# Reordering of the layernorm, transpose and router phases across ScalarE, VectorE and TensorE, with a new SBUF place for the split queries

A Trainium2 kernel in raw Bass, reviewed for correctness before it was run.

## The reference

~~~python
import numpy as np
import jax
import jax.numpy as jnp
def _softmax(x, axis=-1):
    return jax.nn.softmax(x, axis=axis)
def _gelu(x):
    return jax.nn.gelu(x, approximate=True)
def _silu(x):
    return jax.nn.silu(x)
def _sigmoid(x):
    return jax.nn.sigmoid(x)
def _layernorm(x, axis=-1, eps=1e-05):
    m = jnp.mean(x, axis=axis, keepdims=True)
    v = jnp.var(x, axis=axis, keepdims=True)
    return (x - m) / jnp.sqrt(v + eps)
def _scatter_add(tgt, idx, src, axis=0):
    return tgt.at[idx].add(src)
def _segment_sum(src, seg, n):
    return jax.ops.segment_sum(src, seg, n)
kernel_name = 'mk_perceiver_d1_seqx_r2_55089e'
def setup_inputs(seed: int=0):
    np.random.seed(seed)
    _w = jnp.asarray
    def _rec_inputs():
        import jax
        import jax.numpy as jnp
        _rk = jax.random.key(seed)
        x = 7.22e-05 + 1 * jax.random.normal(jax.random.fold_in(_rk, 1), (1, 512, 512), jnp.float32)
        _lenS = 512 - jax.random.randint(jax.random.fold_in(_rk, 7), (1,), 0, max(1, 512 // 4) + 1, jnp.int32)
        _lenS2 = 8192 - jax.random.randint(jax.random.fold_in(_rk, 8), (1,), 0, max(1, 8192 // 4) + 1, jnp.int32)
        _ctx_1024P = jax.random.normal(jax.random.fold_in(_rk, 11), (1, 16, 512), jnp.float32)
        _ctx_1024c = jax.random.dirichlet(jax.random.fold_in(_rk, 511), 0.3 * jnp.ones((16,), jnp.float32), (1, 8192))
        _ctx_1024t = jnp.einsum('bsk,bkd->bsd', _ctx_1024c, _ctx_1024P)
        _ctx_1024t = _ctx_1024t * jax.lax.rsqrt(jnp.mean(jnp.square(_ctx_1024t)) + 1e-12) * 0.953939
        ctx_1024 = 4.13588e-05 + 0.999923 * (_ctx_1024t + 0.3 * jax.random.normal(jax.random.fold_in(_rk, 611), (1, 8192, 512), jnp.float32))
        return (x, ctx_1024)
    x, ctx_1024 = _rec_inputs()
    def _L0_xattn_setup():
        import jax, jax.numpy as jnp
        import numpy as np
        D_MODEL = 512
        NHEAD = 16
        key = jax.random.key(seed)
        ks = jax.random.split(key, 11)
        B, S, D = (4, 1024, D_MODEL)
        scale = 1.0 / np.sqrt(D)
        inp = {'q': jax.random.normal(ks[0], (B, S, D), jnp.float32), 'k': jax.random.normal(ks[1], (B, S, D), jnp.float32), 'v': jax.random.normal(ks[2], (B, S, D), jnp.float32), 'Wq': jax.random.normal(ks[3], (D, D), jnp.float32) * scale, 'bq': jnp.zeros((D,), jnp.float32), 'Wk': jax.random.normal(ks[4], (D, D), jnp.float32) * scale, 'bk': jnp.zeros((D,), jnp.float32), 'Wv': jax.random.normal(ks[5], (D, D), jnp.float32) * scale, 'bv': jnp.zeros((D,), jnp.float32), 'Wo': jax.random.normal(ks[6], (D, D), jnp.float32) * scale, 'bo': jnp.zeros((D,), jnp.float32)}
        return inp
    _L0_xattn_all = _L0_xattn_setup()
    _L0_xattn_in = {k: v for k, v in _L0_xattn_all.items() if k in ('Wq', 'bq', 'Wk', 'bk', 'Wv', 'bv', 'Wo', 'bo')}
    del _L0_xattn_all
    def _L0_attn_setup():
        import jax, jax.numpy as jnp
        import numpy as np
        DIM = 512
        HEADS = 16
        DHEAD = DIM // HEADS
        EPS_NORM = 1e-06
        EPS_DEN = 1e-06
        def rmsnorm(x, w):
            xf = x.astype(jnp.float32)
            return (w * xf * jax.lax.rsqrt(jnp.mean(xf * xf, axis=-1, keepdims=True) + EPS_NORM)).astype(x.dtype)
        key = jax.random.key(seed)
        ks = jax.random.split(key, 6)
        b, n = (4, 2048)
        x = jax.random.normal(ks[0], (b, n, DIM), dtype=jnp.float32)
        W_qkv = jax.random.normal(ks[1], (DIM, 3 * DIM), dtype=jnp.float32) * DIM ** (-0.5)
        qn_w = jnp.ones((DIM,), dtype=jnp.float32)
        kn_w = jnp.ones((DIM,), dtype=jnp.float32)
        W_out = jax.random.normal(ks[2], (DIM, DIM), dtype=jnp.float32) * DIM ** (-0.5)
        b_out = jnp.zeros((DIM,), dtype=jnp.float32)
        return {'x': x, 'W_qkv': W_qkv, 'qn_w': qn_w, 'kn_w': kn_w, 'W_out': W_out, 'b_out': b_out}
    _L0_attn_all = _L0_attn_setup()
    _L0_attn_in = {k: v for k, v in _L0_attn_all.items() if k in ('W_qkv', 'qn_w', 'kn_w', 'W_out', 'b_out')}
    del _L0_attn_all
    def _L0_ffn_setup():
        import jax, jax.numpy as jnp
        import numpy as np
        from jax import lax
        H = 512
        E = 8
        E_MLP = E - 4
        TOP_K = 2
        I = 256
        KC = 4
        SHARED_SCALE = 1.0
        key = jax.random.key(seed)
        ks = jax.random.split(key, 8)
        B, S = (4, 2048)
        s_h = 1.0 / np.sqrt(H)
        s_i = 1.0 / np.sqrt(I)
        return {'hidden_states': jax.random.normal(ks[0], (B, S, H), dtype=jnp.float32), 'Wr': jax.random.normal(ks[1], (H, E), dtype=jnp.float32) * s_h, 'router_bias': jnp.zeros((E,), dtype=jnp.float32), 'Wg': jax.random.normal(ks[2], (E_MLP, H, I), dtype=jnp.float32) * s_h, 'Wu': jax.random.normal(ks[3], (E_MLP, H, I), dtype=jnp.float32) * s_h, 'Wd': jax.random.normal(ks[4], (E_MLP, I, H), dtype=jnp.float32) * s_i, 'conv_w': jax.random.normal(ks[5], (KC, 1, H), dtype=jnp.float32) * (1.0 / np.sqrt(KC)), 'conv_b': jnp.zeros((H,), dtype=jnp.float32)}
    _L0_ffn_all = _L0_ffn_setup()
    _L0_ffn_in = {k: v for k, v in _L0_ffn_all.items() if k in ('Wr', 'router_bias', 'Wg', 'Wu', 'Wd', 'conv_w', 'conv_b')}
    del _L0_ffn_all
    return {'x': x, 'ctx_1024': ctx_1024, 'L0_xattn_Wq': _L0_xattn_in['Wq'], 'L0_xattn_bq': _L0_xattn_in['bq'], 'L0_xattn_Wk': _L0_xattn_in['Wk'], 'L0_xattn_bk': _L0_xattn_in['bk'], 'L0_xattn_Wv': _L0_xattn_in['Wv'], 'L0_xattn_bv': _L0_xattn_in['bv'], 'L0_xattn_Wo': _L0_xattn_in['Wo'], 'L0_xattn_bo': _L0_xattn_in['bo'], 'L0_attn_W_qkv': _L0_attn_in['W_qkv'], 'L0_attn_qn_w': _L0_attn_in['qn_w'], 'L0_attn_kn_w': _L0_attn_in['kn_w'], 'L0_attn_W_out': _L0_attn_in['W_out'], 'L0_attn_b_out': _L0_attn_in['b_out'], 'L0_ffn_Wr': _L0_ffn_in['Wr'], 'L0_ffn_router_bias': _L0_ffn_in['router_bias'], 'L0_ffn_Wg': _L0_ffn_in['Wg'], 'L0_ffn_Wu': _L0_ffn_in['Wu'], 'L0_ffn_Wd': _L0_ffn_in['Wd'], 'L0_ffn_conv_w': _L0_ffn_in['conv_w'], 'L0_ffn_conv_b': _L0_ffn_in['conv_b']}
def reference(x, ctx_1024, L0_xattn_Wq, L0_xattn_bq, L0_xattn_Wk, L0_xattn_bk, L0_xattn_Wv, L0_xattn_bv, L0_xattn_Wo, L0_xattn_bo, L0_attn_W_qkv, L0_attn_qn_w, L0_attn_kn_w, L0_attn_W_out, L0_attn_b_out, L0_ffn_Wr, L0_ffn_router_bias, L0_ffn_Wg, L0_ffn_Wu, L0_ffn_Wd, L0_ffn_conv_w, L0_ffn_conv_b):
    import jax
    import jax.numpy as jnp
    def _L0_xattn_ref(q, k, v, Wq, bq, Wk, bk, Wv, bv, Wo, bo):
        import jax, jax.numpy as jnp
        import numpy as np
        D_MODEL = 512
        NHEAD = 16
        qp = jnp.einsum('bsd,ed->bse', q, Wq) + bq
        kp = jnp.einsum('bsd,ed->bse', k, Wk) + bk
        vp = jnp.einsum('bsd,ed->bse', v, Wv) + bv
        scale = 1.0 / np.sqrt(D_MODEL / NHEAD)
        scores = jnp.einsum('bqd,bkd->bqk', qp, kp) * scale
        attn = jax.nn.softmax(scores, axis=-1)
        out = jnp.einsum('bqk,bkd->bqd', attn, vp)
        return jnp.einsum('bsd,ed->bse', out, Wo) + bo
    def _L0_attn_ref(x, W_qkv, qn_w, kn_w, W_out, b_out):
        import jax, jax.numpy as jnp
        import numpy as np
        DIM = 512
        HEADS = 16
        DHEAD = DIM // HEADS
        EPS_NORM = 1e-06
        EPS_DEN = 1e-06
        def rmsnorm(x, w):
            xf = x.astype(jnp.float32)
            return (w * xf * jax.lax.rsqrt(jnp.mean(xf * xf, axis=-1, keepdims=True) + EPS_NORM)).astype(x.dtype)
        b, n, _ = x.shape
        qkv = x @ W_qkv
        q, k, v = jnp.split(qkv, 3, axis=-1)
        q = rmsnorm(q, qn_w)
        k = rmsnorm(k, kn_w)
        def split_heads(t):
            return t.reshape(b, n, HEADS, DHEAD).transpose(0, 2, 1, 3)
        q, k, v = map(split_heads, (q, k, v))
        q = jax.nn.relu(q).astype(jnp.float32)
        k = jax.nn.relu(k).astype(jnp.float32)
        v = v.astype(jnp.float32)
        kv = jnp.einsum('bhnd,bhne->bhde', k, v)
        out = jnp.einsum('bhnd,bhde->bhne', q, kv)
        k_sum = k.sum(axis=2)
        normalizer = jnp.einsum('bhnd,bhd->bhn', q, k_sum) + EPS_DEN
        out = out / normalizer[..., None]
        out = out.transpose(0, 2, 1, 3).reshape(b, n, DIM)
        return out @ W_out + b_out
    def _L0_ffn_ref(hidden_states, Wr, router_bias, Wg, Wu, Wd, conv_w, conv_b):
        import jax, jax.numpy as jnp
        import numpy as np
        from jax import lax
        H = 512
        E = 8
        E_MLP = E - 4
        TOP_K = 2
        I = 256
        KC = 4
        SHARED_SCALE = 1.0
        B, S, Hd = hidden_states.shape
        T = B * S
        x = hidden_states.reshape(T, Hd)
        scores = jax.nn.sigmoid(x @ Wr)
        _, idx = lax.top_k(scores + router_bias, TOP_K)
        w = jnp.take_along_axis(scores, idx, axis=-1)
        w = w / (jnp.sum(w, axis=-1, keepdims=True) + 1e-09)
        cw = jnp.zeros((T, E), dtype=x.dtype).at[jnp.arange(T)[:, None], idx].add(w)
        g = jnp.einsum('th,ehi->tei', x, Wg)
        u = jnp.einsum('th,ehi->tei', x, Wu)
        hid = jax.nn.silu(g) * u
        mlp_out = jnp.einsum('tei,eih->teh', hid, Wd)
        routed = jnp.einsum('te,teh->th', cw[:, :E_MLP], mlp_out)
        routed = routed + cw[:, E_MLP:E_MLP + 1] * x
        routed = routed + cw[:, E_MLP + 2:E_MLP + 3] * x
        routed = routed + cw[:, E_MLP + 3:E_MLP + 4] * jax.nn.relu(x)
        routed = routed.reshape(B, S, Hd)
        shared = lax.conv_general_dilated(hidden_states, conv_w, window_strides=(1,), padding=[(KC - 1, 0)], dimension_numbers=('NHC', 'HIO', 'NHC'), feature_group_count=Hd) + conv_b
        return routed + SHARED_SCALE * shared
    x = x + _L0_xattn_ref(_layernorm(x, axis=-1), ctx_1024, ctx_1024, L0_xattn_Wq, L0_xattn_bq, L0_xattn_Wk, L0_xattn_bk, L0_xattn_Wv, L0_xattn_bv, L0_xattn_Wo, L0_xattn_bo)
    x = x + _L0_attn_ref(_layernorm(x, axis=-1), L0_attn_W_qkv, L0_attn_qn_w, L0_attn_kn_w, L0_attn_W_out, L0_attn_b_out)
    x = x + _L0_ffn_ref(_layernorm(x, axis=-1), L0_ffn_Wr, L0_ffn_router_bias, L0_ffn_Wg, L0_ffn_Wu, L0_ffn_Wd, L0_ffn_conv_w, L0_ffn_conv_b)
    return x
_drawn_inputs = setup_inputs
def setup_inputs(seed=0):
    import zlib
    import numpy as np
    out = dict(_drawn_inputs(seed))
    spreads = {'L0_xattn_bq': (0.0, 0.1),
     'L0_xattn_bk': (0.0, 0.8),
     'L0_xattn_bv': (0.0, 0.1),
     'L0_xattn_bo': (0.0, 0.1),
     'L0_attn_qn_w': (1.0, 0.6),
     'L0_attn_kn_w': (1.0, 0.6),
     'L0_attn_b_out': (0.0, 0.1),
     'L0_ffn_router_bias': (0.0, 0.1),
     'L0_ffn_conv_b': (0.0, 0.1)}
    factors = {}
    for name, (base, spread) in spreads.items():
        noise = np.random.default_rng([zlib.crc32(name.encode()), seed]).standard_normal(out[name].shape)
        drawn = base * np.exp(spread * noise) if base else spread * noise
        out[name] = jnp.asarray(drawn.astype(out[name].dtype))
    for name, factor in factors.items():
        out[name] = (out[name] * factor).astype(out[name].dtype)
    return out
~~~

## The kernel before

This version passed the check below.

Parts that the change does not touch are left out, as marked.

~~~python
from contextlib import ExitStack
import concourse.bass as bass
from concourse import mybir
ALU = mybir.AluOpType
ACT = mybir.ActivationFunctionType
AX = mybir.AxisListType
F32 = mybir.dt.float32
F32R = mybir.dt.float32r
P = 128
D = 512
C = D // P
T = 512
TT = T // P
KEYS = 8192
KB = 512
NB = KEYS // KB
KC = KB // P
STEPS = NB * TT
GROUP = 2 * TT
GROUPS = STEPS // GROUP
HALF = T // 2
SCALE = float(D // 16) ** -0.5
LN_EPS = 1e-5
RMS_EPS = 1e-6
DEN_EPS = 1e-6
TOP_EPS = 1e-9
DH = 32
HG = P // DH
VW = P + HG
E = 8
EM = 4
HID = 256
IC = HID // P
M = EM * IC
TAPS = 4
WARM = 16
PAD = TAPS - 1
LOWEST = -3.0e38
ARENA = 184
PIECE = C * HID
PIECES = [("g", 0), ("u", 0), ("g", 1), ("u", 1), ("d", 0), ("g", 2), ("u", 2), ("d", 1), ("g", 3), ("u", 3),
          ("d", 2), ("d", 3)]
COLS = {}
NCOLS = 0
for _name, _n in (("bq", C), ("bk", C), ("bv", C), ("qn", C), ("conv_b", C), ("conv_w", C * TAPS), ("wr", C * E)):
    COLS[_name] = NCOLS
    NCOLS += _n
ROWS = {"bo": (0, D), "kn": (D, 2 * D), "b_out": (2 * D, 3 * D), "rb": (3 * D, 3 * D + E)}
NROWS = 3 * D + E
def perceiver_block(nc, x, ctx_t, ctx_n, wq_t, wk_in, wv_t, wo_t, wqkv_in, wout_in, pieces, cols_in, rows_in, out):
    with ExitStack() as stack:
        def sb(name, shape, dt=F32, on=stack):
            return on.enter_context(nc.sbuf_tensor(name, shape, dt))
        def sem(name):
            return stack.enter_context(nc.semaphore(name))
        bank = stack.enter_context(nc.psum_tensor("bank", [P, 8, 512], F32))
        ident = sb("ident", [P, P])
        cols = sb("cols", [P, NCOLS])
        rows = sb("rows", [P, NROWS])
        xs = sb("xs", [P, TT, D])
        xn = sb("xn", [P, TT, D])
# ... lines 62 to 70 left out
        def col(name, i):
            a = COLS[name] + i
            return cols[:, a:a + 1]
        def row(name):
            a, b = ROWS[name]
            return rows[:, a:b]
        def at(kib, name, shape, dt=F32):
            size = 4
            for n in shape[1:]:
                size *= n
            assert kib * 1024 + size <= ARENA * 1024
            return nc.alloc_sbuf_tensor_at(name, shape, dt, offset=base + int(kib * 1024))
        def parts(kib, name, shape):
            size = 4
            for n in shape[1:]:
                size *= n
            return at(kib, name + "_h", shape, F32R), at(kib + size / 1024, name + "_l", shape, F32R)
        xT = parts(0, "xT", [P, C, T])
        wq = parts(16, "wq", [P, C, D])
        wk = parts(32, "wk", [P, C, D])
        wq_raw = at(144, "wq_raw", [P, C, D])
        wk_raw = at(152, "wk_raw", [P, C, D])
        qT = parts(144, "qT", [P, C, T])
        qb = at(164, "qb", [P, C, T])
        wv_raw = at(0, "wv_raw", [P, C, D])
        wo_raw = at(8, "wo_raw", [P, C, D])
        wv = parts(16, "wv", [P, C, D])
        wo = parts(32, "wo", [P, C, D])
        qk = parts(48, "qk", [P, C, T])
        raw_t = [at(64 + 8 * b, f"raw_t{b}", [P, C, KB]) for b in range(2)]
        raw_n = [at(80 + 8 * b, f"raw_n{b}", [P, KC, D]) for b in range(2)]
        ct = [parts(96 + 16 * b, f"ct{b}", [P, C, KB]) for b in range(2)]
        cn = [parts(128 + 16 * b, f"cn{b}", [P, KC, D]) for b in range(2)]
        probs = [at(160 + 2 * b, f"probs{b}", [P, KB]) for b in range(2)]
        pt = [parts(164 + 4 * b, f"pt{b}", [P, KC, P]) for b in range(2)]
        acc = xn
        small = at(175.5, "small", [P, 11 * TT])
# ... lines 108 to 112 left out
        lower = at(173.25, "lower", [P, E, E])
        wr = parts(175.6875, "wr", [P, C, E])
        wqkv = [ct[0], cn[0], ct[1]]
        wout = cn[1]
        vT = parts(48, "vT", [P, C, T])
        square = at(48, "square", [P, D])
        qs = at(64, "qs", [P, TT, D])
# ... lines 120 to 125 left out
        def late_stat(a, *dims):
# ... lines 127 to 131 left out
            sizes = {"abc"[i]: dims[i] for i in range(len(dims))}
            return v.rearrange(f"p ({names}) -> p {names}", **sizes) if len(dims) > 1 else v
        ssq = late_stat(0, TT, 2)
        rms = late_stat(8, TT, 2)
# ... lines 136 to 276 left out
        def _(sp):
            for t in range(0, TT, 2):
                for n in range(t, t + 2):
                    sp.dma_start(xs[:, n, :], x[n]).then_inc(x_loaded[n], 16)
                for e in range(t, t + 2):
                    sp.dma_start(wq_raw[:, e, :], wq_t[e]).then_inc(wq_loaded[e], 16)
            sp.dma_start(cols[:], cols_in).then_inc(cols_loaded, 16)
            sp.dma_start(wk_raw[:], wk_in).then_inc(wk_loaded, 16)
            for b in range(2):
                sp.dma_start(raw_t[b][:], ctx_t[b]).then_inc(raw_loaded[b], 16)
                sp.dma_start(raw_n[b][:], ctx_n[b]).then_inc(raw_loaded[b], 16)
            sp.dma_start(rows[:], rows_in.partition_broadcast(P)).then_inc(rows_loaded, 16)
            sp.wait_ge(q_psum, 2 * C)
            sp.dma_start(wv_raw[:], wv_t).then_inc(wv_loaded, 16)
# ... lines 291 to 298 left out
            for b in range(2):
                sp.wait_ge(ctxl_ready, (NB - 1 + b) * TT)
                sp.dma_start(raw_t[b][:], wqkv_in[2 * b]).then_inc(raw_loaded[b], 16)
                sp.dma_start(raw_n[b][:], wqkv_in[1] if b == 0 else wout_in).then_inc(raw_loaded[b], 16)
            for n in range(2, len(PIECES)):
                sp.wait_ge(piece_ready, n - 1)
# ... lines 305 to 310 left out
        def _(pool):
            pool.memset(ident[:], 0.0).then_inc(ident_ready, 1)
            pool.wait_ge(ident_ready, 1)
            pool.affine_select(out=ident[:], in_=ident[:], compare_op=ALU.not_equal, fill=1.0, base=0,
                               pattern=[[-1, P]], channel_multiplier=1).then_inc(ident_ready, 1)
            for e in range(C):
                pool.wait_ge(wq_high, e + 1)
                pool.tensor_tensor(wq[1][:, e, :], wq_raw[:, e, :], wq[0][:, e, :].bitcast(F32), ALU.subtract).then_inc(wq_ready, 1)
            pool.wait_ge(wk_high, 1)
            pool.tensor_tensor(wk[1][:], wk_raw[:], wk[0][:].bitcast(F32), ALU.subtract).then_inc(wk_ready, 1)
            pool.memset(ones[:], 1.0).then_inc(ones_ready, 1)
            pool.wait_ge(cols_loaded, 16)
            a = COLS["wr"]
            pool.tensor_copy(wr[0][:].rearrange("p c e -> p (c e)"), cols[:, a:a + C * E]).then_inc(wr_high, 1)
            pool.wait_ge(wr_high, 1)
            pool.tensor_tensor(wr[1][:].rearrange("p c e -> p (c e)"), cols[:, a:a + C * E],
                               wr[0][:].rearrange("p c e -> p (c e)").bitcast(F32), ALU.subtract).then_inc(wr_ready, 1)
            pool.wait_ge(xnT_psum, TT)
            pool.memset(acc[:], 0.0).then_inc(acc_cleared, 1)
# ... lines 330 to 378 left out
        def terms_with(e, t):
            return e * TT + t + 1 + 2 * min(TT, IC * (e + 1))
        XT_BANKS = (0, 1, 2, 3)
        Q_BANKS = ((4, 5, 6, 7), (0, 1, 2, 3))
        ON_BANKS = (6, 7, 0, 1)
        V_BANKS = ((2, 3, 4, 5), (6, 7, 0, 1))
        Y_BANKS = (2, 3, 4, 5)
        X1_BANKS = (6, 7, 0, 1)
        KQV_BANKS = (2, 3, 4, 5, 6, 7)
        QT_BANKS = (0, 1)
        KV_BANKS = (2, 3, 4, 5)
        LA_BANKS = (6, 0, 2, 4)
        HEAD_BANKS = (6, 7, 0, 1)
        X2_BANKS = (4, 5, 6, 7)
        MASKS = 2 + 2 * HG + E - 1
        @block.scalar
        def _(act):
            def std_of(n):
                t = n % TT
                act.wait_ge(var_ready, n + 1)
                act.activation(std[:, t:t + 1], var[:, t:t + 1], ACT.Sqrt).then_inc(std_ready, 1)
            def high_xT(n, banks):
                t = n % TT
                act.wait_ge(xnT_psum, n + 1)
                act.copy(xT[0][:, :, t * P:(t + 1) * P],
                         bank[:, banks[t], :].rearrange("p (c t) -> p c t", c=C)).then_inc(xh_ready, 1)
            def apply_of(n):
                t = n % TT
                act.wait_ge(shift_ready, n + 1)
                act.activation(xn[:, t, :], xs[:, t, :], ACT.Identity, bias=shift[:, t:t + 1],
                               scale=rstd[:, t:t + 1]).then_inc(xn_ready, 1)
            def high_wq(e):
                act.wait_ge(wq_loaded[e], 16)
                act.copy(wq[0][:, e, :], wq_raw[:, e, :]).then_inc(wq_high, 1)
            std_of(0)
            apply_of(0)
            std_of(1)
            apply_of(1)
            high_xT(0, XT_BANKS)
            high_wq(0)
            high_xT(1, XT_BANKS)
            std_of(2)
            apply_of(2)
            high_wq(1)
            std_of(3)
            apply_of(3)
            high_xT(2, XT_BANKS)
            high_wq(2)
            high_xT(3, XT_BANKS)
            high_wq(3)
            act.wait_ge(wk_loaded, 16)
            act.copy(wk[0][:], wk_raw[:]).then_inc(wk_high, 1)
            def high_block(u):
                src, dst = (raw_t[0], ct[0][0]) if u < 2 else (raw_n[0], cn[0][0])
                v = 2 * (u % 2)
                act.copy(dst[:, v:v + 2, :], src[:, v:v + 2, :]).then_inc(ctxh_ready, 1)
            def high_q(n):
                c, h = n % C, n // C * HALF
                act.wait_ge(q_psum, n + 1)
                act.activation(qT[0][:, c, h:h + HALF], bank[:, Q_BANKS[n // C][c], h:h + HALF], ACT.Identity,
                               bias=col("bq", c)).then_inc(qTh_ready, 1)
            act.wait_ge(cols_loaded, 16)
            act.wait_ge(wq_ready, C)
            act.wait_ge(wk_ready, 1)
            for n in range(C):
                high_q(n)
            act.wait_ge(raw_loaded[0], 32)
            for n in range(C):
                high_block(n)
                high_q(C + n)
            for n in range(2 * C):
                c, h = n % C, n // C * HALF
                act.wait_ge(qk_psum, n + 1)
                act.copy(qk[0][:, c, h:h + HALF], bank[:, Q_BANKS[n // C][c], h:h + HALF]).then_inc(qkh_ready, 1)
            def step(i, u, last=False):
                if not (isinstance(i, int) and i == 0):
# ... lines 455 to 467 left out
            def next_high(i, t, nb):
                if t == 0:
                    act.wait_ge(raw_loaded[nb], (i + TT - nb * TT) * 4 + 32)
                if t < 2:
                    wait(act, s_done, i - t)
                    act.copy(ct[nb][0][:, 2 * t:2 * t + 2, :], raw_t[nb][:, 2 * t:2 * t + 2, :]).then_inc(ctxh_ready, 1)
                else:
                    v = 2 * (t - 2)
                    wait(act, pv_done, i - t)
# ... lines 477 to 479 left out
            act.wait_ge(wvo_ready, 2)
            high_xT(TT + 0, ON_BANKS)
            high_xT(TT + 1, ON_BANKS)
            next_high(STEPS, 0, 1)
            high_xT(TT + 2, ON_BANKS)
            high_xT(TT + 3, ON_BANKS)
            next_high(STEPS + 1, 1, 1)
            for n in range(2 * C):
                c, h = n % C, n // C * HALF
                act.wait_ge(v_psum, n + 1)
                act.activation(vT[0][:, c, h:h + HALF], bank[:, V_BANKS[n // C][c], h:h + HALF], ACT.Identity,
# ... lines 491 to 493 left out
            for t in range(TT):
                if t >= 2:
                    high_xT(2 * TT + t - 2, X1_BANKS)
                std_of(TT + t)
                apply_of(TT + t)
            act.wait_ge(ctxl_ready, (NB + 2) * TT)
            def root(t, s):
# ... lines 501 to 514 left out
            for t in range(TT):
# ... lines 516 to 523 left out
                if t < 2:
                    high_xT(2 * TT + t + 2, X1_BANKS)
                if t >= 1:
                    queries(t - 1)
            queries(TT - 1)
            for t in range(TT - 1):
                high_xT(3 * TT + t, HEAD_BANKS)
            def whole_xT(t):
                act.wait_ge(xl_ready, 4 * TT + t + 1)
                act.copy(xf[:, :, PAD + t * P:PAD + (t + 1) * P],
                         bank[:, X2_BANKS[t], :].rearrange("p (c t) -> p c t", c=C)).then_inc(xf_ready, 1)
            std_of(2 * TT)
            high_xT(3 * TT + 3, HEAD_BANKS)
            apply_of(2 * TT)
            std_of(2 * TT + 1)
            apply_of(2 * TT + 1)
            high_xT(4 * TT, X2_BANKS)
            std_of(2 * TT + 2)
            apply_of(2 * TT + 2)
            high_xT(4 * TT + 1, X2_BANKS)
            std_of(2 * TT + 3)
            apply_of(2 * TT + 3)
            high_xT(4 * TT + 2, X2_BANKS)
            whole_xT(0)
            whole_xT(1)
            high_xT(4 * TT + 3, X2_BANKS)
            whole_xT(2)
            whole_xT(3)
            def high_hid(m):
                act.wait_ge(hid_full_ready, m + 1)
                wait(act, down_psum, (m - 2) * TT)
                act.copy(hid[m % 3][0][:], hid_full[m % 2][:]).then_inc(hidh_ready, 1)
            act.wait_ge(route_psum, 2)
            act.activation(score_rows[:], bank[0:E, 4, :], ACT.Sigmoid).then_inc(sig_ready, 1)
            for m in range(M):
                act.wait_ge(g_psum, m + 1)
                wait(act, hid_full_ready, m - 1)
                act.activation(act_g[m % 2][:], bank[:, m % 2, :], ACT.Silu).then_inc(silu_ready, 1)
                if m >= 1:
                    high_hid(m - 1)
                if 2 <= m < 2 + TT:
                    t = m - 2
                    act.wait_ge(cw_ready, 1)
                    wait(act, xs_added, 2 * (t - 1))
                    act.activation(relu_x[:, t % 2, :], xn[:, t, :], ACT.Relu, scale=cw[:, t, 7:8]).then_inc(relu_ready, 1)
            high_hid(M - 1)
        @block.vector
        def _(dve):
            lnc = [0]
            def ln_chain(ins):
                ins.then_inc(ln_step, 1)
                lnc[0] += 1
                dve.wait_ge(ln_step, lnc[0])
            def ln_stats(n):
# ... lines 578 to 580 left out
                dve.tensor_scalar(var[:, t:t + 1], mv[:, t, 1:2], LN_EPS, None, ALU.add).then_inc(var_ready, 1)
            def ln_scale(n):
                t = n % TT
                dve.wait_ge(std_ready, n + 1)
                ln_chain(dve.reciprocal(rstd[:, t:t + 1], std[:, t:t + 1]))
                dve.tensor_scalar(shift[:, t:t + 1], mv[:, t, 0:1], rstd[:, t:t + 1], -1.0, ALU.mult,
                                  ALU.mult).then_inc(shift_ready, 1)
            def low_xT(n, banks):
                t = n % TT
                dve.wait_ge(xh_ready, n + 1)
                dve.tensor_tensor(xT[1][:, :, t * P:(t + 1) * P],
                                  bank[:, banks[t], :].rearrange("p (c t) -> p c t", c=C),
                                  xT[0][:, :, t * P:(t + 1) * P].bitcast(F32), ALU.subtract).then_inc(xl_ready, 1)
            def first_norm(t):
                dve.wait_ge(x_loaded[t], 16)
                ln_stats(t)
                ln_scale(t)
            first_norm(0)
            first_norm(1)
            first_norm(2)
            low_xT(0, XT_BANKS)
            low_xT(1, XT_BANKS)
            first_norm(3)
            low_xT(2, XT_BANKS)
            low_xT(3, XT_BANKS)
            def split_low(t, b, q):
                dve.wait_ge(ctxh_ready, q + 1)
                raw, split = (raw_t, ct) if t < 2 else (raw_n, cn)
                v = 2 * (t % 2)
                dve.tensor_tensor(split[b][1][:, v:v + 2, :], raw[b][:, v:v + 2, :],
                                  split[b][0][:, v:v + 2, :].bitcast(F32),
                                  ALU.subtract).then_inc(ctxl_ready, 1)
            dve.wait_ge(cols_loaded, 16)
            def low_q(n):
                c, h = n % C, n // C * HALF
                dve.wait_ge(qTh_ready, n + 1)
                dve.tensor_scalar(qb[:, c, h:h + HALF], bank[:, Q_BANKS[n // C][c], h:h + HALF], col("bq", c),
                                  col("bk", c), ALU.add, ALU.mult).then_inc(qb_step, 1)
                dve.scalar_tensor_tensor(out=qT[1][:, c, h:h + HALF], in0=bank[:, Q_BANKS[n // C][c], h:h + HALF],
                                         scalar=col("bq", c), in1=qT[0][:, c, h:h + HALF].bitcast(F32), op0=ALU.add,
                                         op1=ALU.subtract).then_inc(qTl_ready, 1)
            def low_qk(n):
                c, h = n % C, n // C * HALF
                dve.wait_ge(qkh_ready, n + 1)
                dve.tensor_tensor(qk[1][:, c, h:h + HALF], bank[:, Q_BANKS[n // C][c], h:h + HALF],
                                  qk[0][:, c, h:h + HALF].bitcast(F32), ALU.subtract).then_inc(qkl_ready, 1)
            for n in range(C):
                low_q(n)
# ... lines 629 to 702 left out
            for t in range(TT):
# ... lines 704 to 706 left out
                ln_stats(TT + t)
                ln_scale(TT + t)
                if t >= 2:
                    low_xT(2 * TT + t - 2, X1_BANKS)
            def over_rms(t, s):
                n = 2 * t + s
# ... lines 713 to 717 left out
            for t in range(TT):
# ... lines 719 to 725 left out
                if t < 2:
                    low_xT(2 * TT + t + 2, X1_BANKS)
            dve.wait_ge(masks_ready, MASKS)
            for c in range(C):
                dve.wait_ge(kv_psum, c + 1)
                dve.tensor_tensor(kv[:, c, :], bank[:, KV_BANKS[c], 0:VW], kvmask[:], ALU.mult).then_inc(kv_ready, 1)
            for t in range(TT):
                dve.wait_ge(la_psum, t + 1)
                la = bank[:, LA_BANKS[t]:LA_BANKS[t] + 2, 0:2 * VW].rearrange("p b (g w) -> p b g w", g=2)
                dve.tensor_scalar(norm[:, t].rearrange("p (b g) h -> p b g h", b=2), la[:, :, :, P:VW], DEN_EPS, None,
                                  ALU.add).then_inc(norm_ready, 1)
                dve.wait_ge(norm_ready, t + 1)
                dve.reciprocal(rnorm[:, t], norm[:, t]).then_inc(rnorm_ready, 1)
                dve.wait_ge(rnorm_ready, t + 1)
                for b in range(2):
                    ins = dve.tensor_tensor(
                        heads[:, t, b * 2 * P:(b + 1) * 2 * P].rearrange("p (g h e) -> p g h e", g=2, h=HG),
                        la[:, b, :, 0:P].rearrange("p g (h e) -> p g h e", h=HG),
                        rnorm[:, t, 2 * b:2 * b + 2, :].unsqueeze(3).to_broadcast([P, 2, HG, DH]), ALU.mult)
                ins.then_inc(heads_ready, 1)
                if t >= 1:
                    low_xT(3 * TT + t - 1, HEAD_BANKS)
            for t in range(TT):
                dve.wait_ge(z_psum, t + 1)
                dve.wait_ge(bout_added, t + 1)
                dve.tensor_tensor(xs[:, t, :], xs[:, t, :], bank[:, HEAD_BANKS[t], :], ALU.add).then_inc(x2_ready, 1)
                dve.wait_ge(x2_ready, t + 1)
                ln_stats(2 * TT + t)
                ln_scale(2 * TT + t)
                if t == 0:
                    low_xT(4 * TT - 1, HEAD_BANKS)
                if t == 2:
                    low_xT(4 * TT, X2_BANKS)
                    low_xT(4 * TT + 1, X2_BANKS)
            low_xT(4 * TT + 2, X2_BANKS)
            low_xT(4 * TT + 3, X2_BANKS)
            rc = [0]
            def route(ins):
                ins.then_inc(route_step, 1)
                rc[0] += 1
                dve.wait_ge(route_step, rc[0])
            def router():
                dve.wait_ge(scoreT_psum, 1)
                scores = bank[:, 5, 0:TT * E].rearrange("p (t e) -> p t e", t=TT)
                dve.tensor_copy(sig[:], scores).then_inc(route_step, 1)
                rc[0] += 1
                route(dve.tensor_tensor(biased[:], scores, row("rb").unsqueeze(1).to_broadcast([P, TT, E]), ALU.add))
                for t in range(TT):
                    mine = biased[:, t, :].unsqueeze(2).to_broadcast([P, E, E])
                    others = biased[:, t, :].unsqueeze(1).to_broadcast([P, E, E])
                    dve.tensor_tensor(above[:, t], others, mine, ALU.is_gt)
                    ins = dve.tensor_tensor(tied[:, t], others, mine, ALU.is_equal)
                route(ins)
                route(dve.tensor_tensor(tied[:], tied[:], lower[:].unsqueeze(1).to_broadcast([P, TT, E, E]), ALU.mult))
                route(dve.tensor_tensor(above[:], above[:], tied[:], ALU.add))
                route(dve.reduce_sum(rank[:], above[:], AX.X))
                route(dve.scalar_tensor_tensor(out=gate[:], in0=rank[:], scalar=1.5, in1=sig[:], op0=ALU.is_lt, op1=ALU.mult))
                route(dve.reduce_sum(gsum[:], gate[:], AX.X))
                route(dve.tensor_scalar(gsum[:], gsum[:], TOP_EPS, None, ALU.add))
                route(dve.reciprocal(grec[:], gsum[:]))
                dve.tensor_tensor(cw[:], gate[:], grec[:].unsqueeze(2).to_broadcast([P, TT, E]), ALU.mult).then_inc(cw_ready, 1)
                dve.wait_ge(cw_ready, 1)
                route(dve.tensor_tensor(cw_id[:], cw[:, :, 4], cw[:, :, 6], ALU.add))
            def experts(m):
                dve.wait_ge(silu_ready, m + 1)
                dve.wait_ge(u_psum, m + 1)
                wait(dve, hid_ready, m - 1)
                dve.tensor_tensor(hid_full[m % 2][:], act_g[m % 2][:], bank[:, 2 + m % 2, :], ALU.mult).then_inc(hid_full_ready, 1)
# ... lines 794 to 799 left out
            def add_term(t, in0, scalar):
                wait(dve, xs_added, last_term[t])
                if scalar is None:
                    ins = dve.tensor_tensor(xs[:, t, :], xs[:, t, :], in0, ALU.add)
                else:
                    ins = dve.scalar_tensor_tensor(out=xs[:, t, :], in0=in0, scalar=scalar, in1=xs[:, t, :],
                                                   op0=ALU.mult, op1=ALU.add)
# ... lines 807 to 809 left out
            def add_expert(e):
                for t in range(TT):
                    dve.wait_ge(down_psum, (e * IC + IC - 1) * TT + t + 1)
                    add_term(t, bank[:, 4 + t, :], cw[:, t, e:e + 1])
            convc = [0]
# ... lines 815 to 818 left out
            dve.wait_ge(pads_ready, 2)
            dve.wait_ge(xf_ready, TT)
            for m in range(M):
                if m >= 4 and m % IC == 0:
# ... lines 823 to 855 left out
        def _(pe):
            def transpose_tile(src, t, dst):
                for c in range(C):
                    ins = pe.transpose(bank[:, dst, c * P:(c + 1) * P], src[:, t, c * P:(c + 1) * P], ident[:])
                return ins
            def project(dst, lhs, rhs, starts=True, stops=True, cols=slice(0, 512), rows=slice(0, P)):
                n = len(lhs)
                for c in range(n):
                    (a_h, a_l), (b_h, b_l) = lhs[c], rhs[c]
                    for k, (a, b) in enumerate(((a_h, b_h), (a_h, b_l), (a_l, b_h))):
                        ins = pe.matmul(bank[rows, dst, cols], a, b, start=(starts and c == 0 and k == 0),
                                        stop=(stops and c == n - 1 and k == 2))
                return ins
            def cut(w, c, a, b):
                return w[0][:, c, a:b], w[1][:, c, a:b]
            pe.wait_ge(ident_ready, 2)
            for n in range(WARM):
                pe.matmul(bank[:, 7, 0:P], ident[:], ident[:], start=True, stop=True)
            def transpose_x(t):
                pe.wait_ge(xn_ready, t + 1)
                transpose_tile(xn, t, XT_BANKS[t]).then_inc(xnT_psum, 1)
            def q_half(h, e):
                pe.wait_ge(xl_ready, 2 * (h + 1))
                pe.wait_ge(wq_ready, e + 1)
                part = slice(h * HALF, (h + 1) * HALF)
                project(Q_BANKS[h][e], [cut(wq, e, c * P, (c + 1) * P) for c in range(C)],
                        [cut(xT, c, part.start, part.stop) for c in range(C)], cols=part).then_inc(q_psum, 1)
            transpose_x(0)
            transpose_x(1)
            q_half(0, 0)
            transpose_x(2)
            q_half(0, 1)
            transpose_x(3)
            q_half(0, 2)
            q_half(0, 3)
            for e in range(C):
                q_half(1, e)
            pe.wait_ge(wk_ready, 1)
            for h in range(2):
                pe.wait_ge(qTl_ready, (h + 1) * C)
                part = slice(h * HALF, (h + 1) * HALF)
                for c in range(C):
                    project(Q_BANKS[h][c], [cut(wk, e, c * P, (c + 1) * P) for e in range(C)],
                            [cut(qT, e, part.start, part.stop) for e in range(C)], cols=part).then_inc(qk_psum, 1)
            def scores(i, u):
                t, b, m = u % TT, u % 2, (u // TT) % 2
                if isinstance(i, int) and i < 3:
                    pe.wait_ge(qkl_ready, C + 1 + i if i < 2 else 2 * C)
                if t == 0:
                    pe.wait_ge(ctxl_ready, i + 2)
                wait(pe, exp_done, i - 1)
                ins = project(b, [cut(qk, c, t * P, (t + 1) * P) for c in range(C)],
                              [cut(ct[m], c, 0, KB) for c in range(C)])
                ins.then_inc(s_done, 1)
                if isinstance(i, int) and i == 0:
# ... lines 911 to 915 left out
            def transposes(i, u):
# ... lines 917 to 919 left out
                for c in range(KC):
                    ins = pe.transpose(bank[:, 2 + b, c * P:(c + 1) * P], probs[b][:, c * P:(c + 1) * P], ident[:])
                ins.then_inc(t_done, 1)
            def weighted_sums(i, u):
# ... lines 924 to 927 left out
                wait(pe, acc_done, i - 1)
                ins = project(4 + b, [cut(pt[b], c, 0, P) for c in range(KC)],
                              [cut(cn[m], c, 0, D) for c in range(KC)])
                ins.then_inc(pv_done, 1)
            def step(i, u, last=False):
# ... lines 933 to 942 left out
            def v_half(h, e):
                pe.wait_ge(xl_ready, TT + 2 * (h + 1))
                part = slice(h * HALF, (h + 1) * HALF)
                project(V_BANKS[h][e], [cut(wv, c, e * P, (e + 1) * P) for c in range(C)],
                        [cut(xT, c, part.start, part.stop) for c in range(C)], cols=part).then_inc(v_psum, 1)
            transposes(STEPS - 1, GROUP - 1)
            transpose_output(0)
# ... lines 950 to 965 left out
            for t in range(TT):
# ... lines 967 to 969 left out
                project(Y_BANKS[t], [cut(vT, e, t * P, (t + 1) * P) for e in range(C)],
                        [cut(wo, e, 0, D) for e in range(C)]).then_inc(y_psum, 1)
            transpose_x1(1)
            def transpose_q(t):
# ... lines 974 to 979 left out
            for t in range(TT):
                pe.wait_ge(xl_ready, 2 * TT + t + 1)
                for s, (w, done) in enumerate(((wqkv[1], k2_psum), (wqkv[0], q2_psum), (wqkv[2], v2_psum))):
                    n = 3 * t + s
                    if n < 4:
                        pe.wait_ge(x1_ready, n + 1)
                    elif n < 6:
                        pe.wait_ge(xl_ready, 2 * TT + n - 3)
                    if n >= 6:
                        pe.wait_ge((kw_ready, qs_ready, v_ready)[s], t - 1)
                    project(KQV_BANKS[n % 6], [cut(xT, c, t * P, (t + 1) * P) for c in range(C)],
                            [cut(w, c, 0, D) for c in range(C)]).then_inc(done, 1)
                if t < 2:
                    transpose_x1(t + 2)
                if t >= 1:
                    if t == 1:
                        pe.wait_ge(xl_ready, 3 * TT - 1)
                    if t == 2:
                        pe.wait_ge(xl_ready, 3 * TT)
                    transpose_q(t - 1)
            transpose_q(TT - 1)
# ... lines 1001 to 1019 left out
            def transpose_heads(t):
                pe.wait_ge(heads_ready, t + 1)
                transpose_tile(heads, t, HEAD_BANKS[t]).then_inc(xnT_psum, 1)
            def transpose_x2(t):
                pe.wait_ge(xn_ready, 3 * TT + t + 1)
                transpose_tile(xn, t, X2_BANKS[t]).then_inc(xnT_psum, 1)
            transpose_heads(0)
            linear(TT - 1)
            transpose_heads(1)
            for t in range(TT):
                pe.wait_ge(xl_ready, 3 * TT + t + 1)
                if t == TT - 1:
                    transpose_x2(0)
                project(HEAD_BANKS[t], [cut(xT, c, t * P, (t + 1) * P) for c in range(C)],
                        [cut(wout, c, 0, D) for c in range(C)]).then_inc(z_psum, 1)
                if t < 2:
                    transpose_heads(t + 2)
            def route_half(h):
                pe.wait_ge(xf_ready, 1)
                pe.wait_ge(xl_ready, 4 * TT + 2 * (h + 1))
                pe.wait_ge(wr_ready, 1)
                part = slice(h * HALF, (h + 1) * HALF)
                project(4, [cut(wr, c, 0, E) for c in range(C)], [cut(xT, c, part.start, part.stop) for c in range(C)],
                        cols=part, rows=slice(0, E)).then_inc(route_psum, 1)
            def expert(kind, e, chunks):
                return [w[:].rearrange("p (c n) -> p c n", c=chunks) for w in piece[order[kind, e]]]
            def up(m, part=slice(0, T)):
                e, i = m // IC, m % IC
                pe.wait_ge(xl_ready, 4 * TT + part.stop // P)
                x_parts = [cut(xT, c, part.start, part.stop) for c in range(C)]
                pe.wait_ge(piece_ready, order["g", e] + 1)
                wait(pe, silu_ready, m - 1)
                gates = project(m % 2, [cut(expert("g", e, C), c, i * P, (i + 1) * P) for c in range(C)], x_parts, cols=part)
                if part.stop == T:
                    gates.then_inc(g_psum, 1)
                pe.wait_ge(piece_ready, order["u", e] + 1)
                wait(pe, hid_full_ready, m - 1)
                values = project(2 + m % 2, [cut(expert("u", e, C), c, i * P, (i + 1) * P) for c in range(C)], x_parts, cols=part)
                if part.stop == T:
                    values.then_inc(u_psum, 1)
            def down(m):
                e, i = m // IC, m % IC
                pe.wait_ge(piece_ready, order["d", e] + 1)
                pe.wait_ge(hid_ready, m + 1)
                if m == 0:
                    pe.wait_ge(xf_ready, TT)
                    pe.wait_ge(route_step, 2)
                for t in range(TT):
                    if e > 0 and i == 0:
                        pe.wait_ge(xs_added, terms_with(e - 1, t))
                    project(4 + t, [tuple(h[:, t * P:(t + 1) * P] for h in hid[m % 3])],
                                  [cut(expert("d", e, IC), i, 0, D)], starts=(i == 0),
                            stops=(i == IC - 1)).then_inc(down_psum, 1)
            first, second = slice(0, HALF), slice(HALF, T)
            transpose_x2(1)
            transpose_x2(2)
            route_half(0)
            up(0, first)
            transpose_x2(3)
            up(1, first)
            route_half(1)
            up(0, second)
            pe.wait_ge(sig_ready, 1)
            pe.wait_ge(xf_ready, 2)
            for t in range(TT):
                ins = pe.transpose(bank[:, 5, t * E:(t + 1) * E], score_rows[:, t * P:(t + 1) * P], ident[0:E, 0:E])
            ins.then_inc(scoreT_psum, 1)
            up(1, second)
            for m in range(2, M):
                up(m)
                down(m - 2)
            pe.wait_ge(conv_ready, C)
            pe.wait_ge(silu_ready, M)
            pe.wait_ge(hid_full_ready, M)
            for t in range(TT):
                for c in range(C):
                    ins = pe.transpose(bank[:, t, c * P:(c + 1) * P], conv[:, c, t * P:(t + 1) * P], ident[:])
                ins.then_inc(conv_psum, 1)
            down(M - 2)
            down(M - 1)
def kernel(x, ctx_1024, L0_xattn_Wq, L0_xattn_bq, L0_xattn_Wk, L0_xattn_bk, L0_xattn_Wv, L0_xattn_bv, L0_xattn_Wo,
           L0_xattn_bo, L0_attn_W_qkv, L0_attn_qn_w, L0_attn_kn_w, L0_attn_W_out, L0_attn_b_out, L0_ffn_Wr,
# ... lines 1102 to 1133 left out
    args = {name: nc.dram_tensor(name, a.shape, mybir.dt.from_np(a.dtype), kind="ExternalInput").ap()
            for name, a in arrays.items()}
    out = nc.dram_tensor("out", (TT, P, D), F32, kind="ExternalOutput").ap()
# ... lines 1137 to 1140 left out
~~~

## The change

The change shortens the start and the entry to the expert stage. Layernorm statistics, scale steps and the two halves of each transposed split are interleaved so that ScalarE, VectorE and TensorE wait less on one another, and fewer warm-up matmuls are issued. The split queries `qT` move away from the raw weight buffers, so ScalarE no longer waits for GpSimd to finish with those weights. The router becomes one full-width projection after the first expert's `gates` and `values` matmuls. Its sigmoid and score transposes then run beside the third gate projection.

~~~diff
--- before.py
+++ after.py
@@ -32,9 +32,9 @@
 HID = 256
 IC = HID // P
 M = EM * IC
 TAPS = 4
-WARM = 16
+WARM = 10
 PAD = TAPS - 1
 LOWEST = -3.0e38
 ARENA = 184
 PIECE = C * HID
@@ -89,9 +89,9 @@
         wq = parts(16, "wq", [P, C, D])
         wk = parts(32, "wk", [P, C, D])
         wq_raw = at(144, "wq_raw", [P, C, D])
         wk_raw = at(152, "wk_raw", [P, C, D])
-        qT = parts(144, "qT", [P, C, T])
+        qT = parts(112, "qT", [P, C, T])
         qb = at(164, "qb", [P, C, T])
         wv_raw = at(0, "wv_raw", [P, C, D])
         wo_raw = at(8, "wo_raw", [P, C, D])
         wv = parts(16, "wv", [P, C, D])
@@ -412,21 +412,21 @@
                 act.copy(wq[0][:, e, :], wq_raw[:, e, :]).then_inc(wq_high, 1)
             std_of(0)
             apply_of(0)
             std_of(1)
+            high_xT(0, XT_BANKS)
             apply_of(1)
-            high_xT(0, XT_BANKS)
+            std_of(2)
             high_wq(0)
             high_xT(1, XT_BANKS)
-            std_of(2)
             apply_of(2)
             high_wq(1)
+            high_xT(2, XT_BANKS)
             std_of(3)
+            high_wq(2)
             apply_of(3)
-            high_xT(2, XT_BANKS)
-            high_wq(2)
+            high_wq(3)
             high_xT(3, XT_BANKS)
-            high_wq(3)
             act.wait_ge(wk_loaded, 16)
             act.copy(wk[0][:], wk_raw[:]).then_inc(wk_high, 1)
             def high_block(u):
                 src, dst = (raw_t[0], ct[0][0]) if u < 2 else (raw_n[0], cn[0][0])
@@ -437,10 +437,8 @@
                 act.wait_ge(q_psum, n + 1)
                 act.activation(qT[0][:, c, h:h + HALF], bank[:, Q_BANKS[n // C][c], h:h + HALF], ACT.Identity,
                                bias=col("bq", c)).then_inc(qTh_ready, 1)
             act.wait_ge(cols_loaded, 16)
-            act.wait_ge(wq_ready, C)
-            act.wait_ge(wk_ready, 1)
             for n in range(C):
                 high_q(n)
             act.wait_ge(raw_loaded[0], 32)
             for n in range(C):
@@ -532,36 +530,35 @@
                 act.wait_ge(xl_ready, 4 * TT + t + 1)
                 act.copy(xf[:, :, PAD + t * P:PAD + (t + 1) * P],
                          bank[:, X2_BANKS[t], :].rearrange("p (c t) -> p c t", c=C)).then_inc(xf_ready, 1)
             std_of(2 * TT)
+            apply_of(2 * TT)
             high_xT(3 * TT + 3, HEAD_BANKS)
-            apply_of(2 * TT)
             std_of(2 * TT + 1)
             apply_of(2 * TT + 1)
             high_xT(4 * TT, X2_BANKS)
             std_of(2 * TT + 2)
+            high_xT(4 * TT + 1, X2_BANKS)
             apply_of(2 * TT + 2)
-            high_xT(4 * TT + 1, X2_BANKS)
+            high_xT(4 * TT + 2, X2_BANKS)
             std_of(2 * TT + 3)
             apply_of(2 * TT + 3)
-            high_xT(4 * TT + 2, X2_BANKS)
-            whole_xT(0)
-            whole_xT(1)
             high_xT(4 * TT + 3, X2_BANKS)
-            whole_xT(2)
-            whole_xT(3)
+            for t in range(TT):
+                whole_xT(t)
             def high_hid(m):
                 act.wait_ge(hid_full_ready, m + 1)
                 wait(act, down_psum, (m - 2) * TT)
                 act.copy(hid[m % 3][0][:], hid_full[m % 2][:]).then_inc(hidh_ready, 1)
-            act.wait_ge(route_psum, 2)
-            act.activation(score_rows[:], bank[0:E, 4, :], ACT.Sigmoid).then_inc(sig_ready, 1)
             for m in range(M):
                 act.wait_ge(g_psum, m + 1)
                 wait(act, hid_full_ready, m - 1)
                 act.activation(act_g[m % 2][:], bank[:, m % 2, :], ACT.Silu).then_inc(silu_ready, 1)
                 if m >= 1:
                     high_hid(m - 1)
+                if m == 1:
+                    act.wait_ge(route_psum, 1)
+                    act.activation(score_rows[:], bank[0:E, 4, :], ACT.Sigmoid).then_inc(sig_ready, 1)
                 if 2 <= m < 2 + TT:
                     t = m - 2
                     act.wait_ge(cw_ready, 1)
                     wait(act, xs_added, 2 * (t - 1))
@@ -590,19 +587,22 @@
                 dve.wait_ge(xh_ready, n + 1)
                 dve.tensor_tensor(xT[1][:, :, t * P:(t + 1) * P],
                                   bank[:, banks[t], :].rearrange("p (c t) -> p c t", c=C),
                                   xT[0][:, :, t * P:(t + 1) * P].bitcast(F32), ALU.subtract).then_inc(xl_ready, 1)
-            def first_norm(t):
+            def first_stats(t):
                 dve.wait_ge(x_loaded[t], 16)
                 ln_stats(t)
-                ln_scale(t)
-            first_norm(0)
-            first_norm(1)
-            first_norm(2)
+            first_stats(0)
+            ln_scale(0)
+            first_stats(1)
+            ln_scale(1)
+            first_stats(2)
             low_xT(0, XT_BANKS)
+            ln_scale(2)
             low_xT(1, XT_BANKS)
-            first_norm(3)
+            first_stats(3)
             low_xT(2, XT_BANKS)
+            ln_scale(3)
             low_xT(3, XT_BANKS)
             def split_low(t, b, q):
                 dve.wait_ge(ctxh_ready, q + 1)
                 raw, split = (raw_t, ct) if t < 2 else (raw_n, cn)
@@ -742,23 +742,23 @@
                         heads[:, t, b * 2 * P:(b + 1) * 2 * P].rearrange("p (g h e) -> p g h e", g=2, h=HG),
                         la[:, b, :, 0:P].rearrange("p g (h e) -> p g h e", h=HG),
                         rnorm[:, t, 2 * b:2 * b + 2, :].unsqueeze(3).to_broadcast([P, 2, HG, DH]), ALU.mult)
                 ins.then_inc(heads_ready, 1)
-                if t >= 1:
+                if 1 <= t < TT - 1:
                     low_xT(3 * TT + t - 1, HEAD_BANKS)
             for t in range(TT):
                 dve.wait_ge(z_psum, t + 1)
                 dve.wait_ge(bout_added, t + 1)
                 dve.tensor_tensor(xs[:, t, :], xs[:, t, :], bank[:, HEAD_BANKS[t], :], ALU.add).then_inc(x2_ready, 1)
                 dve.wait_ge(x2_ready, t + 1)
                 ln_stats(2 * TT + t)
+                if t < 2:
+                    low_xT(3 * TT + 2 + t, HEAD_BANKS)
+                else:
+                    low_xT(4 * TT + 2 * (t - 2), X2_BANKS)
                 ln_scale(2 * TT + t)
-                if t == 0:
-                    low_xT(4 * TT - 1, HEAD_BANKS)
                 if t == 2:
-                    low_xT(4 * TT, X2_BANKS)
                     low_xT(4 * TT + 1, X2_BANKS)
-            low_xT(4 * TT + 2, X2_BANKS)
             low_xT(4 * TT + 3, X2_BANKS)
             rc = [0]
             def route(ins):
                 ins.then_inc(route_step, 1)
@@ -881,10 +881,10 @@
                 project(Q_BANKS[h][e], [cut(wq, e, c * P, (c + 1) * P) for c in range(C)],
                         [cut(xT, c, part.start, part.stop) for c in range(C)], cols=part).then_inc(q_psum, 1)
             transpose_x(0)
             transpose_x(1)
+            transpose_x(2)
             q_half(0, 0)
-            transpose_x(2)
             q_half(0, 1)
             transpose_x(3)
             q_half(0, 2)
             q_half(0, 3)
@@ -1029,35 +1029,38 @@
             for t in range(TT):
                 pe.wait_ge(xl_ready, 3 * TT + t + 1)
                 if t == TT - 1:
                     transpose_x2(0)
+                    transpose_x2(1)
                 project(HEAD_BANKS[t], [cut(xT, c, t * P, (t + 1) * P) for c in range(C)],
                         [cut(wout, c, 0, D) for c in range(C)]).then_inc(z_psum, 1)
                 if t < 2:
                     transpose_heads(t + 2)
-            def route_half(h):
+            def route():
                 pe.wait_ge(xf_ready, 1)
-                pe.wait_ge(xl_ready, 4 * TT + 2 * (h + 1))
+                pe.wait_ge(xl_ready, 5 * TT)
                 pe.wait_ge(wr_ready, 1)
-                part = slice(h * HALF, (h + 1) * HALF)
-                project(4, [cut(wr, c, 0, E) for c in range(C)], [cut(xT, c, part.start, part.stop) for c in range(C)],
-                        cols=part, rows=slice(0, E)).then_inc(route_psum, 1)
+                project(4, [cut(wr, c, 0, E) for c in range(C)], [cut(xT, c, 0, T) for c in range(C)],
+                        rows=slice(0, E)).then_inc(route_psum, 1)
             def expert(kind, e, chunks):
                 return [w[:].rearrange("p (c n) -> p c n", c=chunks) for w in piece[order[kind, e]]]
-            def up(m, part=slice(0, T)):
+            def gates(m, part=slice(0, T)):
                 e, i = m // IC, m % IC
                 pe.wait_ge(xl_ready, 4 * TT + part.stop // P)
-                x_parts = [cut(xT, c, part.start, part.stop) for c in range(C)]
                 pe.wait_ge(piece_ready, order["g", e] + 1)
                 wait(pe, silu_ready, m - 1)
-                gates = project(m % 2, [cut(expert("g", e, C), c, i * P, (i + 1) * P) for c in range(C)], x_parts, cols=part)
+                ins = project(m % 2, [cut(expert("g", e, C), c, i * P, (i + 1) * P) for c in range(C)],
+                              [cut(xT, c, part.start, part.stop) for c in range(C)], cols=part)
                 if part.stop == T:
-                    gates.then_inc(g_psum, 1)
+                    ins.then_inc(g_psum, 1)
+            def values(m, part=slice(0, T)):
+                e, i = m // IC, m % IC
                 pe.wait_ge(piece_ready, order["u", e] + 1)
                 wait(pe, hid_full_ready, m - 1)
-                values = project(2 + m % 2, [cut(expert("u", e, C), c, i * P, (i + 1) * P) for c in range(C)], x_parts, cols=part)
+                ins = project(2 + m % 2, [cut(expert("u", e, C), c, i * P, (i + 1) * P) for c in range(C)],
+                              [cut(xT, c, part.start, part.stop) for c in range(C)], cols=part)
                 if part.stop == T:
-                    values.then_inc(u_psum, 1)
+                    ins.then_inc(u_psum, 1)
             def down(m):
                 e, i = m // IC, m % IC
                 pe.wait_ge(piece_ready, order["d", e] + 1)
                 pe.wait_ge(hid_ready, m + 1)
@@ -1070,24 +1073,25 @@
                     project(4 + t, [tuple(h[:, t * P:(t + 1) * P] for h in hid[m % 3])],
                                   [cut(expert("d", e, IC), i, 0, D)], starts=(i == 0),
                             stops=(i == IC - 1)).then_inc(down_psum, 1)
             first, second = slice(0, HALF), slice(HALF, T)
-            transpose_x2(1)
             transpose_x2(2)
-            route_half(0)
-            up(0, first)
+            gates(0, first)
+            values(0, first)
             transpose_x2(3)
-            up(1, first)
-            route_half(1)
-            up(0, second)
-            pe.wait_ge(sig_ready, 1)
-            pe.wait_ge(xf_ready, 2)
-            for t in range(TT):
-                ins = pe.transpose(bank[:, 5, t * E:(t + 1) * E], score_rows[:, t * P:(t + 1) * P], ident[0:E, 0:E])
-            ins.then_inc(scoreT_psum, 1)
-            up(1, second)
+            for m, part in ((1, first), (0, second), (1, second)):
+                gates(m, part)
+                values(m, part)
+            route()
             for m in range(2, M):
-                up(m)
+                gates(m)
+                if m == 2:
+                    pe.wait_ge(sig_ready, 1)
+                    pe.wait_ge(xf_ready, 2)
+                    for t in range(TT):
+                        ins = pe.transpose(bank[:, 5, t * E:(t + 1) * E], score_rows[:, t * P:(t + 1) * P], ident[0:E, 0:E])
+                    ins.then_inc(scoreT_psum, 1)
+                values(m)
                 down(m - 2)
             pe.wait_ge(conv_ready, C)
             pe.wait_ge(silu_ready, M)
             pe.wait_ge(hid_full_ready, M)
~~~

## The check

The check is the build for the chip, then a run in the instruction-level simulator with its race detector on. The run must end, and the outputs must be finite and agree with the reference within bounds. The ways it can end:

A. it passes
B. a data race: two accesses to the same memory (SBUF, PSUM or DRAM) that nothing orders, a PSUM bank conflict among them
C. a semaphore race: a wait that different increments can meet, or an increment or clear that is not ordered with a wait and can change what the wait sees
D. deadlock or hang: instructions wait on each other for ever, whether the build finds the cycle, the simulator stops, or the run times out
E. NaN or inf turns up in an output or on the way
F. wrong values: finite, but they differ from the reference by more than the check allows
G. a read of memory that was never written or still holds another tile's data, or an access out of bounds
H. the build refuses the kernel: no space, an operand or instruction that the hardware rules do not allow, or a check of the builder such as low-precision accumulation
I. the chip stops the program with an error

## The review, before the run

**`qT` at 112 KiB.** Each part is 4·512·4 bytes = 8 KiB, so `qT` covers 112 to 128 KiB, which is exactly `ct[1]`. `ct[0]` ends at 112 and `cn[0]` starts at 128. In the query phase, ScalarE and VectorE split only block 0, into `ct[0]` and `cn[0]`.
- `ct[1]` is first written by `next_high` in the steps. By then ScalarE has passed `act.wait_ge(qk_psum, n + 1)` up to 2C.
- TensorE's last `qk_psum` follows every read of `qT` and its wait on `qTl_ready`, so VectorE's read of `qT[0]` is covered too.
- VectorE's low half of `ct[1]` follows `ctxh_ready`. Safe.

**Removed waits on `wq_ready` and `wk_ready`.** They guarded GpSimd's reads of `wq_raw` and `wk_raw`. Those bytes (144 to 160) are next overwritten as `cn[1]`. TensorE waits for both semaphores before the work that raises `qk_psum`, so the order still holds.

**First layernorm.** VectorE runs stats0, scale0, stats1, scale1, stats2, low0, scale2, low1, stats3, low2, scale3, low3.
- low0 needs `xh_ready` 1, which ScalarE gives before `apply_of(1)`. scale2 needs `std_of(2)`, which follows only apply1.
- low2 needs high2, which needs xn 3 and `transpose_x(2)`. That transpose now precedes `q_half(0, 0)`. scale3 needs `std_of(3)`, which needs stats3, already issued.
- No cycle. The second query half reuses banks 0–3 only after `xl_ready` 4.

**Heads to x2 (TT = 4).** The `xnT_psum` counts are heads 13–16 and x2 17–20. ScalarE's highs run 12 to 19 in order, and VectorE's lows do too: 12 and 13 in the linear-attention loop, 14 and 15 at t = 0 and 1, 16 and 17 at t = 2, 18 at t = 3, then 19.
- z2 waits for xl 15, and low 14 needs only heads2, transposed after z0. z3 waits for xl 16.
- `transpose_x2(1)` before z3 needs xn 14, which comes from z1, low 15 and `std_of(9)`. None needs z3.
- std10 follows high16, whose transpose is issued before z3. std11 follows high18, whose transpose follows z3. No cycle.
- Banks 4 and 5 are free after `heads_ready` 4. Banks 6 and 7 (z0, z1) are free through xn 15 and 16.
- `gates(0, first)` takes bank 0 after z2 was read. `gates(1, first)` takes bank 1 after `transpose_x2(3)`, hence after z3's add.
- High17 writes tile 1 of `xT` while z3 may read tile 3. These columns are disjoint.

**Half-width groups.** The second half's start clears written bits over its bank, but the first half is finished and its data stays, as the Trainium skill's PSUM page describes. The old order used the same pattern.

**Router.** `route()` waits for xf 1, so bank 4's three readers are done. It increments `route_psum` once and ScalarE now waits for 1. The output is 8 × 512 fp32, one bank. Score transposes enter bank 5 after `sig_ready` and xf 2. `down(0)` takes bank 4 after the sigmoid, and bank 5 after `route_step` 2, past both VectorE reads.

**Expert handshakes.** `gates(2)` needs silu 1 and `values(2)` needs `hid_full_ready` 1. `g_psum` and `u_psum` still rise once per m.

**Least trust.** The sigmoid now comes after `high_hid(0)`, which waits for `experts(0)`. If VectorE called `router()` before `experts(0)`, there would be a cycle: `scoreT_psum`, `sig_ready`, `hid_full_ready`, `experts(0)`.
- The call is in lines not shown. The four lines left out after `convc = [0]` fit a chain helper like `ln_chain`, and the lines just before the loop hold only two waits. The call therefore seems to sit inside the loop, most naturally after `experts(0)` or `experts(1)`.
- Either place is live, and so is one just before `experts(1)`. `score_rows` also lives later now, so an unseen alias with `act_g` or `hid` would matter.

**Numerics.** The sums are unchanged. The single 512-column route uses the same three products in the same order. The warm-up count has no reader.

Chances: A 0.82, B 0.05, C 0.01, D 0.07, E 0.005, F 0.025, G 0.01, H 0.005, I 0.005.
Forecast: A.

## The result

The version passed the check.

## Which parts matter

Each of these was run through the same check:

- the change without its part at lines 542 to 557 (from `apply_of(2 * TT + 2)`) of the kernel before: deadlocked ("DeadlockException: Deadlock detected! / simulate(): machine quiescent with 29 timeline(s) still parked — deadlock: /   core 0 I-1723: parked on SemWait { wait: SyncWait { sync_type: semaphore, id: 137, ant_name: Some("xh_ready"), wait_mode: sem_ge_imm, wait_value: Some(19), wait_reg: None }, receive_overhead_ns: 7 }")
- the change without its part at lines 564 to 746 (from `if 2 <= m < 2 + TT:`) of the kernel before: failed with a data race ("PsumBankConflict: PSUM bank conflict (core 0): DVE READ(bank) and the earlier PE WRITE(bank) both use PSUM bank 0, partitions 0-31, and nothing orders them: the earlier instruction is PE instruction #2425 and engine DVE is only synchronized with PE instructions through #2406. Two engines may not access one 2048-byte PSUM bank within the same 32-partition quadrant at the same time, reads included and whether or not their bytes overlap (here partitions 0-127 on PE and 0-127 on DVE): the bank is one single-ported RAM per partition and the hardware does not ")
- the change without its part at lines 1033 to 1089 (from `project(HEAD_BANKS[t], [cut(xT, c, t * P, (t + 1) * P) for c in range(`) of the kernel before: deadlocked ("DeadlockException: Deadlock detected! / simulate(): machine quiescent with 17 timeline(s) still parked — deadlock: /   core 0 I-1727: parked on SemWait { wait: SyncWait { sync_type: semaphore, id: 137, ant_name: Some("xh_ready"), wait_mode: sem_ge_imm, wait_value: Some(20), wait_reg: None }, receive_overhead_ns: 7 }")

## Why

Each engine issues its own code in order, so every reorder here must match the orders of the other engines. Three runs with a part left out show which matches carry weight. Trip numbers use TT = 4.

**Last splits, ScalarE against VectorE.** On trip t = 3 VectorE runs `ln_stats(2 * TT + t)`, then `low_xT(18)` from the `else` branch, then `ln_scale(11)`. `low_xT(18)` waits for `xh_ready` 19, which `high_xT(4 * TT + 2, X2_BANKS)` gives. The new ScalarE code has that call before `std_of(2 * TT + 3)` and `apply_of(2 * TT + 3)`.

With lines 542 to 557 left old, ScalarE meets `apply_of(11)` first. It waits for `shift_ready` 12, which comes from `ln_scale(11)`, and that stands behind `low_xT(18)` on VectorE. `high_xT(18)` stands behind the apply. The run deadlocked, parked on `xh_ready` 19, which fits this cycle. That variant also keeps a wait for `route_psum` 2, although `route()` raises it once. This second fault follows from the code and is not separately shown.

**Router projection and `whole_xT`.** ScalarE now issues all `whole_xT` copies after `high_xT(4 * TT + 3, X2_BANKS)`, which needs `transpose_x2(3)`. TensorE's `route()` waits for `xf_ready` 1 and comes after `transpose_x2(3)`, so it is live.

With lines 1033 to 1089 left old, TensorE meets `route_half(0)`, with its wait for `xf_ready` 1, before `transpose_x2(3)`. ScalarE meets `high_xT(19)` before `whole_xT(0)`. Each waits for the other. VectorE is parked on `xh_ready` 20 in `low_xT(19)`; by this reading it is held up by the cycle and not part of it.

**One split per tile.** The linear-attention loop now has `if 1 <= t < TT - 1:` and splits tiles 12 and 13. The next loop splits 14 and 15 through `low_xT(3 * TT + 2 + t, HEAD_BANKS)`.

With lines 564 to 746 left old, `if t >= 1:` splits tile 14 in the first loop and the next loop splits it again. The first split raises `xl_ready` to 15, which lets z2 write `HEAD_BANKS[2]`, bank 0. The second split reads bank 0 with nothing between them. The tool reported a VectorE read against a TensorE write on bank 0. The instruction numbers are not counted out here. This variant also has no sigmoid at all, so it would have lacked `sig_ready` later on; the conflict was reported first.

**Moved `qT`.** It shares 112 to 128 KiB with `ct[1]`. TensorE waits for `qTl_ready` before it reads `qT`, and ScalarE passes `act.wait_ge(qk_psum, n + 1)` up to 2C before the steps write `ct[1]`. The dropped waits guarded `wq_raw` and `wk_raw`, which `qT` no longer covers. With the old address and no waits, `high_q(n)` would still follow `wq_ready` n + 1 through `q_psum` before it writes over slice n of `wq_raw`. `low_q(0)`, though, would need only `qTh_ready` 1, with nothing behind it that waits for `wk_ready`, and its write to `qT[1]` could land in `wk_raw` while GpSimd still reads it. Not run.

**Late sigmoid.** It follows `high_hid(0)`, so it needs `experts(0)`. `values(0, second)` and `route()` both precede the expert loop on TensorE, and the score transposes come after `gates(2)`, whose only wait on the expert handshakes is `silu_ready` 1. The pass rules out a router call ahead of `experts(0)`. It does not show where the call stands.

**Not settled.** No run isolates the start-up reorder, the `qT` move or the lower `WARM`. The old VectorE start order is also live.

## On a chip

The pass says nothing about whether the new order is faster: the Trainium skill's TensorE page says the array's clock depends on recent activity, so the effect of `WARM = 10` needs a measurement on a chip. For correctness, nothing shown points to a difference on a chip.

## The review in hindsight

The forecast was right. The deciding step was the walk through the head and x2 phase, in particular "std11 follows high18, whose transpose follows z3. No cycle." That is the very order whose reversal deadlocked. Listing lows 12 to 19 once each also covered the double split behind the bank 0 conflict.

One liveness check was missing. The review used `route()`'s wait on `xf_ready` 1 only to show that bank 4 was free: "`route()` waits for xf 1, so bank 4's three readers are done." It did not ask whether `whole_xT(0)`, now behind `high_xT(4 * TT + 3, X2_BANKS)`, could still run before TensorE needed it. The answer is in the code, since `route()` comes after `transpose_x2(3)`, and the run with the old TensorE part hung at a wait that the older placement explains.

The place named as least trusted, the router call against `experts(0)`, proved live. That doubt was fair, because the call is in lines left out.

## What to carry to other kernels

When work is reordered on one in-order engine, write the new sequence beside the sequences of its partners and check that every wait's producer is not behind something that needs the waiter. A wait used to prove a buffer free must also be checked for liveness. When a step moves from one loop to another, count that each tile is handled exactly once: a repeated step also raises its semaphore once more and can read a PSUM bank already handed on.
